# A change to a kernel

A Trainium2 kernel in raw Bass. Each change is traced through the code before it is run; then its result is given, and at the end why.

## The kernel

This version passes the check below. Parts that the changes do not touch are left out, as marked.

~~~python
from contextlib import ExitStack
import concourse.bass as bass
from concourse import mybir
P = 128
F32 = mybir.dt.float32
BF16 = mybir.dt.bfloat16
I32 = mybir.dt.int32
U32 = mybir.dt.uint32
ALU = mybir.AluOpType
ACT = mybir.ActivationFunctionType
AX_X = mybir.AxisListType.X
S, D, H, HD = 2048, 256, 16, 64
L = 1601
E, FF = 8, 512
EPS = 1e-5
DT = D // P
KT = -(-L // P)
LP = KT * P
ST = S // P
PAIRS = H // 2
QC = 512
CH = S // QC
QT = QC // P
VW = 2 * HD + 1
BLOCKS = 2 * CH
LAG = 2
PRING = 4
QK_UNITS = 8
# ... lines 29 to 32 left out
class Plan:
    def __init__(self, kt):
        self.kt = kt
        self.gsize = [2] * (kt // 2) + [1] * (kt % 2)
        self.groups = len(self.gsize)
        self.pool_groups = (1, self.groups // 2 + 1)
        self.dve_groups = tuple(m for m in range(self.groups) if m not in self.pool_groups)
# ... lines 40 to 70 stand in the diff
    def row_block(self, s):
        i, m = divmod(s, self.groups)
        return i + 1 if m == self.groups - 2 else None
    def hook_slot(self, k):
        return self.groups * (1 + k // 2) + (0, 2)[k % 2]
    def v_tiles(self, v):
        return range(4 * v, min(4 * v + 4, self.kt))
    def unit_block(self, u):
        kind, c = divmod(u, 4)
# ... lines 80 to 92 left out
def need(eng, sem, index, per, count, least=0):
    if isinstance(index, int):
        if per * index + count > 0:
            eng.wait_ge(sem, per * index + count)
    else:
        assert per * least + count > 0
        eng.wait_ge(sem, index * per + count)
def hi_half(ap):
    return ap.bitcast(BF16)
def build(nc, x, ctx_in, length, g, b, w_pairs, b_pairs, bv_cols, wo, bo, gate, w_exp, rope, keypos, consts, out):
    o_dram = nc.dram_tensor("attention_out", [S, H * HD], F32, kind="Internal").ap()
    x_slots = nc.dram_tensor("expert_inputs", [MT * P, 2 * D], BF16, kind="Internal").ap()
    y_slots = nc.dram_tensor("expert_outputs", [MT * P, D], F32, kind="Internal").ap()
    with ExitStack() as whole:
        def sem(name):
            return whole.enter_context(nc.semaphore(name))
        def maker(stack):
            def sb(name, shape, dt=F32):
                return stack.enter_context(nc.sbuf_tensor(name, shape, dt))
            def pb(name, shape, dt=F32):
                return stack.enter_context(nc.psum_tensor(name, shape, dt))
            return sb, pb
        sb, _ = maker(whole)
# ... lines 116 to 118 left out
        ident_b = sb("ident_b", [P, P], BF16)
# ... lines 120 to 125 left out
        with ExitStack() as upto_attend:
            sb, _ = maker(upto_attend)
            XH = sb("XH", [P, DT, S], BF16)
            XL = sb("XL", [P, DT, S], BF16)
            CHI = sb("CHI", [P, DT, LP], BF16)
            CLO = sb("CLO", [P, DT, LP], BF16)
# ... lines 132 to 138 left out
            bqk = sb("bqk", [P, 2])
# ... lines 140 to 143 left out
def prepare(nc, sem, maker, have):
# ... lines 145 to 149 left out
    w32, w_hi, w_lo, bqk, w_loaded, w_hi_made, w_lo_made = (have[k] for k in (
        "w32", "w_hi", "w_lo", "bqk", "w_loaded", "w_hi_made", "w_lo_made"))
    XH, XL, CHI, CLO, ropeq, ropek, invalid, validc, ident_b, eps_col, ident = (have[k] for k in (
        "XH", "XL", "CHI", "CLO", "ropeq", "ropek", "invalid", "validc", "ident_b", "eps_col", "ident"))
    NT = KT + ST
    with ExitStack() as ctx:
        sb, pb = maker(ctx)
# ... lines 157 to 164 left out
        groups = [(r, t, min(t + GN, z)) for r, (a, z) in enumerate(rounds) for t in range(a, z, GN)]
# ... lines 166 to 204 left out
        turns = [(CHI, CLO, d, t, min(4, KT - t), 0) for t in range(0, KT, 4) for d in range(DT)]
        turns += [(XH, XL, d, t, min(4, ST - t), KT) for t in range(0, ST, 4) for d in range(DT)]
        C_TURNS = sum(at == 0 for *_, at in turns)
        with nc.Block() as block:
# ... lines 209 to 228 left out
            def _(act):
# ... lines 230 to 254 left out
                for n, (r, t, z) in enumerate(groups[:C_GROUPS]):
                    for j in range(t, z):
                        ins = act.activation(Z[:, j, :], Z[:, j, :], ACT.Identity, scale=rstd[:, n, j - t:j - t + 1],
                                             bias=shift[:, n, j - t:j - t + 1])
# ... lines 259 to 275 left out
            def _(dve):
# ... lines 277 to 305 left out
                def mask(n):
                    hi, lo, d, t, k, at = turns[n]
# ... lines 308 to 310 left out
                def low(n):
                    hi, lo, d, t, k, at = turns[n]
                    dve.wait_ge(hi_made, n + 1)
                    dve.tensor_tensor(lo[:, d, t * P:(t + k) * P], T32[:, n % NS, 0:k * P],
                                      hi[:, d, t * P:(t + k) * P], ALU.subtract).then_inc(lo_made, 1)
# ... lines 316 to 343 left out
            def _(pool):
# ... lines 345 to 353 left out
                pool.tensor_tensor(w_lo[:], w32[:], w_hi[:], ALU.subtract).then_inc(w_lo_made, 1)
# ... lines 355 to 382 left out
def attend(nc, sem, maker, have):
    XH, XL, CHI, CLO, ropeq, ropek, invalid, validc, ident_b = (have[k] for k in (
        "XH", "XL", "CHI", "CLO", "ropeq", "ropek", "invalid", "validc", "ident_b"))
    w_pairs, b_pairs, o_dram = (have[k] for k in ("w_pairs", "b_pairs", "o_dram"))
    w32, w_hi, w_lo, bqk, w_loaded, w_hi_made, w_lo_made = (have[k] for k in (
        "w32", "w_hi", "w_lo", "bqk", "w_loaded", "w_hi_made", "w_lo_made"))
    length = have["length"].unsqueeze(0)
    with ExitStack() as ctx:
        sb, pb = maker(ctx)
        Q1 = [sb(f"Q1_{a}", [P, S], BF16) for a in range(2)]
# ... lines 393 to 401 stand in the diff
        by_cos = sb("by_cos", [P, QC])
        by_sin = sb("by_sin", [P, QC])
        turned_raw = sb("turned_raw", [P, QC])
        turned = sb("turned", [P, 2, QC])
# ... lines 406 to 412 stand in the diff
        o_sum = sb("o_sum", [P, QT, HD])
# ... lines 414 to 437 stand in the diff
        rden_made = sem("rden_made")
        o_summed = sem("o_summed")
        o_made = sem("o_made")
# ... lines 441 to 446 stand in the diff
            program(PAIRS - 1, True)
        with nc.Block() as block:
            @block.tensor
            def _(pe):
                def program(pl):
                    def project(pair, u, least=0):
# ... lines 453 to 463 stand in the diff
                            steps = [(w, z, d) for d in range(DT) for w, z in ((w_hi, hi), (w_hi, lo), (w_lo, hi))]
                            for j, (w, z, d) in enumerate(steps):
                                ins = pe.matmul(pj[:, 0:n], w[:, kind, d, :], z[:, d, cols], start=j == 0, stop=j == len(steps) - 1)
                        else:
                            for k, t in enumerate(pl.v_tiles(u - QK_UNITS)):
                                steps = [(z, w, d) for d in range(DT) for z, w in ((CHI, w_hi), (CHI, w_lo), (CLO, w_hi))]
# ... lines 470 to 477 stand in the diff
                        if m == 0:
# ... lines 479 to 503 stand in the diff
                        a, _ = set_of(i)
                        if s in (0, pl.groups * CH):
# ... lines 506 to 512 left out
                        for j, (n, t) in enumerate(pl.tiles_of(s)):
                            hi = hi_half(prob[:, s % PRING, j, :])
                            for qt in range(QT):
                                at = (qt % 2) * VW
                                pe.matmul(pv[:, qt // 2, at:at + VW], hi[:, 2 * qt * P + 1:2 * (qt + 1) * P:2], VV[a][:, t, :],
                                          start=t == 0 and qt % 2 == 0, stop=False, skip_group_check=True)
# ... lines 519 to 555 stand in the diff
                for_key_count(pe, length, program)
            @block.scalar
            def _(act):
                def program(pl):
# ... lines 560 to 595 stand in the diff
                        if 0 <= k - QK_UNITS < pl.v_units:
# ... lines 597 to 607 stand in the diff
                        act.activation(o_raw[:, i % 2, :, :].rearrange("p (b t) v -> p b t v", b=2),
                                       pv[:, :, 0:2 * VW].rearrange("p b (t v) -> p b t v", t=2), ACT.Copy).then_inc(o_copied, 1)
# ... lines 610 to 636 stand in the diff
                            evacuate(0, k)
                        if 0 <= k - QK_UNITS < pl.v_units:
# ... lines 639 to 645 stand in the diff
                for_key_count(act, length, program)
            @block.vector
            def _(dve):
# ... lines 649 to 655 stand in the diff
                        kind, cols, n = pl.unit_block(u)
                        need(dve, cos_done, pair, QK_UNITS, u + 1, least)
                        need(dve, sin_done, pair, QK_UNITS, u + 1, least)
                        need(dve, qk_lo_made, pair, QK_UNITS, u - 1, least)
                        if kind == 0:
                            dve.tensor_tensor(turned[:, u % 2, 0:n], by_cos[:, 0:n], by_sin[:, 0:n], ALU.add).then_inc(turn_done, 1)
                            return
                        dve.tensor_tensor(turned_raw[:, 0:n], by_cos[:, 0:n], by_sin[:, 0:n], ALU.add).then_inc(raw_done, 1)
                        need(dve, raw_done, pair, 4, u - 4 + 1, least)
                        if u == 4:
                            dve.tensor_copy(key0[:], turned_raw[:, 0:1]).then_inc(key0_made, 1)
                            need(dve, key0_made, pair, 1, 1, least)
                        dve.scalar_tensor_tensor(out=turned[:, u % 2, 0:n], in0=invalid[:, cols], scalar=key0[:, 0:1],
# ... lines 669 to 694 stand in the diff
                        need(dve, o_copied, p, BLOCKS, i + 1 + 1)
# ... lines 696 to 722 stand in the diff
                    for k in range(pl.units + 2):
                        if 0 <= k - QK_UNITS < pl.v_units:
                            v_lo(0, k - QK_UNITS)
                        if 0 <= k - 2 < QK_UNITS:
# ... lines 727 to 737 stand in the diff
                for_key_count(dve, length, program)
            @block.gpsimd
            def _(pool):
                def program(pl):
                    def split_weights(pair, least=0):
                        need(pool, w_hi_made, pair, 1, 1, least)
                        pool.tensor_tensor(w_lo[:], w32[:], w_hi[:], ALU.subtract).then_inc(w_lo_made, 1)
                    def sines(pair, u, least=0):
                        kind, cols, n = pl.unit_block(u)
                        need(pool, swapped[u % 4], pair, 64 * 2, 64 * (u // 4 + 1), least)
                        need(pool, turn_done, pair, QK_UNITS, u, least)
                        pool.tensor_tensor(by_sin[:, 0:n], q32s[:, u % 4, 0:n], (ropeq, ropek)[kind][:, 1, cols], ALU.mult).then_inc(sin_done, 1)
                    def qk_lo(pair, u, least=0):
                        kind, cols, n = pl.unit_block(u)
# ... lines 752 to 765 stand in the diff
                        need(pool, rden_made, p, BLOCKS, i + 1)
                        pool.tensor_tensor(o_sum[:], o_raw[:, i % 2, :, 0:HD], o_raw[:, i % 2, :, HD:2 * HD], ALU.add).then_inc(o_summed, 1)
                        need(pool, o_summed, p, BLOCKS, i + 1)
                        need(pool, o_stored[i % 2], p, 16 * BLOCKS // 2, 16 * (i // 2 + 1))
                        pool.tensor_tensor(o_out[:, i % 2, :, :], o_sum[:], rden[:, i % 2, :].unsqueeze(2).to_broadcast([P, QT, HD]),
                                           ALU.mult).then_inc(o_made, 1)
# ... lines 772 to 778 stand in the diff
                        for s in range(LAG, BLOCKS * pl.groups + LAG):
                            slot(p, s, last)
                            if not last:
                                if s == pl.groups - 1:
                                    split_weights(p + 1, 1)
                                for k in range(pl.units + 2):
                                    if s == pl.hook_slot(k):
                                        hooks(p + 1, k, 1)
                    pool.sem_inc(o_made, 2)
                    for k in range(QK_UNITS + 3):
                        if 0 <= k - 1 < QK_UNITS:
# ... lines 790 to 795 stand in the diff
                for_key_count(pool, length, program)
            @block.sync
            def _(sp):
# ... lines 799 to 805 stand in the diff
                                sp.dma_start(q32s[a:a + 32, u % 4, 0:n], q32[z:z + 32, u % 4, 0:n]).then_inc(swapped[u % 4], 16)
                    def load_q(pair, a):
                        need(sp, qk_lo_made, pair, QK_UNITS, 4, 0 if isinstance(pair, int) else 1)
                        r = slice(a * HD, (a + 1) * HD)
                        sp.dma_start(Q1[a][0:HD, :], next_hi[0][r, :]).then_inc(q_loaded[a], 16)
                        sp.dma_start(Q1[a][HD:P, :], next_hi[0][r, :]).then_inc(q_loaded[a], 16)
# ... lines 812 to 822 stand in the diff
                    def store(p, i):
# ... lines 824 to 826 left out
                        sp.dma_start(rows[:, :, bass.ds(p * P + a * HD, HD)], o_out[:, i % 2, :, :]).then_inc(o_stored[i % 2], 16)
# ... lines 828 to 846 left out
                    for i in range(2):
                        sp.sem_inc(o_stored[i], 16)
# ... lines 849 to 859 left out
def experts(nc, sem, maker, have):
    x, gate, w_exp, o_dram, out, wo_hi, wo_lo, bob = (have[k] for k in (
        "x", "gate", "w_exp", "o_dram", "out", "wo_hi", "wo_lo", "bob"))
    ident, ident_b, eps_col, rank8, cst, x_slots, y_slots, zeroed = (have[k] for k in (
        "ident", "ident_b", "eps_col", "rank8", "cst", "x_slots", "y_slots", "zeroed"))
    with ExitStack() as both:
        sb, _ = maker(both)
# ... lines 867 to 873 left out
def project_out(nc, sem, maker, have):
# ... lines 875 to 880 left out
    with ExitStack() as ctx:
        sb, pb = maker(ctx)
# ... lines 883 to 911 left out
        with nc.Block() as block:
# ... lines 913 to 919 left out
            def _(act):
# ... lines 921 to 926 left out
                for step in range(STEPS):
                    t = step
                    if t < ST:
# ... lines 930 to 932 left out
                        act.activation(OH[:, t % 2, :, :], ot[t % 2][:].rearrange("p b k c -> p (b k) c"), ACT.Copy).then_inc(oh_made, 1)
                    t = step - 2
                    if 0 <= t < ST:
                        act.wait_ge(mv_made, t + 1)
                        act.activation(std[:, t % 2:t % 2 + 1], mv[:, t % 2, 1:2], ACT.Sqrt, bias=eps_col[:]).then_inc(sd_made, 1)
                    t = step - 4
                    if 0 <= t < ST:
# ... lines 940 to 942 left out
                        act.activation(YF[:, t % 2, :, :], yt[:, 0:DT, :], ACT.Copy).then_inc(yf_made, 1)
# ... lines 944 to 1036 left out
    cst, rank8, ident_b, x_slots, y_slots, zeroed = (have[k] for k in ("cst", "rank8", "ident_b", "x_slots", "y_slots", "zeroed"))
    at = P + KT + E
# ... lines 1039 to 1046 left out
        sb, pb = maker(ctx)
# ... lines 1048 to 1060 left out
        slot = sb("slot", [P, 2, ST], U32)
# ... lines 1062 to 1085 left out
        py = [pb(f"py{i}", [P, 512]) for i in range(2)]
# ... lines 1087 to 1124 left out
                def turn(q, tiles_, last):
                    for j in tiles_:
                        if not last or j + 2 < tiles_.stop:
                            load(j + 2, q)
                        store(j - 1, q)
# ... lines 1130 to 1156 left out
                def turn(q, tiles_, last):
                    for j in tiles_:
                        silu(j, q)
                        results(j - 1, q)
# ... lines 1161 to 1272 left out
                def low(i, q=0):
                    need(dve, hid_made, q, TURN, i + 1 + 1)
                    dve.tensor_tensor(hid_lo[:, i % 2, :], hid[:, i % 2, :], hi_half(hid[:, i % 2, :])[:, 1::2],
                                      ALU.subtract).then_inc(hid_lo_made, 1)
# ... lines 1277 to 1280 left out
                def turn(q, tiles_, last):
                    for j in tiles_:
                        turn_low(j - 1, q)
                        hidden(j, q)
                        if not last or j + 1 < tiles_.stop:
                            turn_x(j + 1, q)
                        low(j, q)
# ... lines 1288 to 1351 left out
                def turn(q, tiles_, last):
                    def owner_of(j):
                        return pe.value_load(owner[0:1, bass.ds(q * TURN + j, 1)], min_val=0, max_val=E - 1)
                    before, mine = owner_of(0), owner_of(1)
                    for j in tiles_:
                        up(mine, 0, j, q)
                        turn_hidden(j - 1, q)
                        up(mine, 1, j, q)
                        if not last or j + 1 < tiles_.stop:
                            turn_x(j + 1, q)
                        down(before, j - 1, q)
                        if j + 1 < tiles_.stop:
                            before, mine = mine, owner_of(j + 1)
# ... lines 1365 to 1389 left out
    order = np.concatenate([np.arange(0, HD, 2), np.arange(1, HD, 2)])
    cols = (np.arange(H)[:, None] * HD + order[None, :]).reshape(-1)
# ... lines 1392 to 1406 left out
    key = np.arange(LP, dtype=np.float32)
# ... lines 1408 to 1425 left out
~~~

## The check

Each version is built for the chip and then run in the instruction-level simulator with its race detector on. The run must end, and the outputs must be finite and agree with the reference within bounds. A version can fail by a data race, a semaphore race, a deadlock, NaN or inf, wrong values, a read of memory that it has not written, or a refusal by the build. The simulator fills memory that was never written with NaN and refuses most reads of bytes that still belong to an earlier tile.

## Change 1, to the kernel above

~~~diff
--- before.py
+++ after.py
@@ -40,31 +40,37 @@
         self.kc = kt * P // 4
         self.v_units = -(-kt // 4)
         self.units = QK_UNITS + self.v_units
-        if kt * P <= 3 * 512:
-            self.width = -(-kt * P // 3)
-            self.parts = [[min(j * self.width, kt * P - self.width)] for j in range(3)]
-            self.part_slots = 3
-        else:
-            self.width = -(-L // 4)
-            self.parts = [[2 * h * self.width, (2 * h + 1) * self.width] for h in range(2)]
-            self.part_slots = 1
-        self.block_parts = QT * len(self.parts)
-        order = [m % self.groups for m in range(-2, self.groups - 2)]
-        each = [self.block_parts // self.groups] * self.groups
-        for j in sorted(range(self.groups), key=lambda j: order[j] not in self.pool_groups)[:self.block_parts % self.groups]:
-            each[j] += 1
-        self.parts_at = [list(range(sum(each[:j]), sum(each[:j + 1]))) for j in range(self.groups)]
+        self.pad = self.units % 2
+        self.lead = self.units + self.pad
+        self.turns = BLOCKS * kt + self.lead
+        self.first_part = self.groups - 6
+        self.places = [self.placed(last) for last in (False, True)]
+    def placed(self, last):
+        place, at = {}, self.lead
+        for s in range(BLOCKS * self.groups + LAG):
+            for n, t in self.tiles_of(s):
+                place["tile", n] = at
+                at += 1
+            for u in range(self.units):
+                if s == self.hook_slot(u) and not last:
+                    place["unit", u] = at
+                    at += 1
+        return place
+    def tile_place(self, n, last):
+        return self.places[last]["tile", n]
+    def unit_place(self, u):
+        return self.places[False]["unit", u]
+    def v_before(self, place):
+        for v in range(self.v_units):
+            if self.unit_place(QK_UNITS + v) == place - 2:
+                return v
+        return None
     def tiles_of(self, s):
         i, m = divmod(s, self.groups)
         return [(self.kt * i + 2 * m + j, 2 * m + j) for j in range(self.gsize[m])]
     def parts_of(self, s):
         i, m = divmod(s, self.groups)
-        ahead, at = (2, m - self.groups + 2) if m >= self.groups - 2 else (1, m + 2)
-        return [(i + ahead, n // len(self.parts), n % len(self.parts)) for n in self.parts_at[at]]
-    def part_banks(self, qt, h):
-        n = len(self.parts[h])
-        first = (len(self.parts) * qt + h) % self.part_slots * n
-        return range(first, first + n)
+        return [(i + 1 + (self.first_part + qt < 0), qt) for qt in range(QT) if (self.first_part + qt) % self.groups == m]
     def column_block(self, s):
         i, m = divmod(s, self.groups)
         return i + 1 if m == self.groups - 3 else None
@@ -393,9 +399,11 @@
         Q2 = [sb(f"Q2_{a}", [HD + 1, S], BF16) for a in range(2)]
         K1 = [sb(f"K1_{a}", [P, LP], BF16) for a in range(2)]
         K2 = [sb(f"K2_{a}", [HD + 1, LP], BF16) for a in range(2)]
+        KD = [sb(f"KD_{a}", [P, LP // 2], BF16) for a in range(2)]
         VV = [sb(f"VV_{a}", [P, KT, VW], BF16) for a in range(2)]
         next_hi = [sb("next_q_hi", [P, S], BF16), sb("next_k_hi", [P, LP], BF16)]
         next_lo = [sb("next_q_lo", [P, S], BF16), sb("next_k_lo", [P, LP], BF16)]
+        next_kd = sb("next_kd", [P, LP // 2], BF16)
         next_v = sb("next_v", [P, 2, KT, VW], BF16)
         q32 = sb("q32", [P, 4, QC])
         q32s = sb("q32s", [P, 4, QC])
@@ -406,7 +414,8 @@
         key0 = sb("key0", [P, 1])
         prob = sb("prob", [P, PRING, 2, QC])
         prob_lo = sb("prob_lo", [P, PRING, 2, QC], BF16)
-        part_max = sb("part_max", [P, 2, QT, 3])
+        above = sb("above", [P, 2, 2, LP // 4])
+        part_max = sb("part_max", [P, 2, QT])
         max_col = sb("max_col", [P, QT], BF16)
         o_raw = sb("o_raw", [P, 2, QT, VW])
         rden = sb("rden", [P, 2, QT])
@@ -414,24 +423,24 @@
         o_out = sb("o_out", [P, 2, QT, HD])
         sc = [pb(f"sc{i}", [P, QC]) for i in range(2)]
         pv = pb("pv", [P, 2, 512])
-        mx = pb("mx", [P, 3, 512])
-        pj = pb("pj", [P, 512])
-        pj_ready = sem("pj_ready")
-        pj_read_act = sem("pj_read_act")
+        mx_first = pb("mx_first", [P, 2, 512])
+        mx_diff = pb("mx_diff", [P, 2, 512])
+        unit_ready = sem("unit_ready")
+        sc_read = sem("sc_read")
         swapped = [sem(f"swapped{i}") for i in range(4)]
         cos_done, sin_done, raw_done, turn_done = sem("cos_done"), sem("sin_done"), sem("raw_done"), sem("turn_done")
         key0_made = sem("key0_made")
-        qk_hi_made, qk_lo_made = sem("qk_hi_made"), sem("qk_lo_made")
-        v_hi_made, v_lo_made = sem("v_hi_made"), sem("v_lo_made")
+        qk_hi_made, qk_lo_made, kd_made = sem("qk_hi_made"), sem("qk_lo_made"), sem("kd_made")
+        v_lo_made = sem("v_lo_made")
         q_loaded = [sem("q_loaded0"), sem("q_loaded1")]
         k_loaded = [sem("k_loaded0"), sem("k_loaded1")]
         v_loaded = [sem("v_loaded0"), sem("v_loaded1")]
         ones_made = sem("ones_made")
         scores_ready = sem("scores_ready")
-        exp_done = sem("exp_done")
         lo_dve, lo_pool = sem("lo_dve"), sem("lo_pool")
         pv_done = sem("pv_done")
         part_ready = sem("part_ready")
+        above_made = sem("above_made")
         part_read = sem("part_read")
         col_made, row_ready, row_made = sem("col_made"), sem("row_ready"), sem("row_made")
         o_copied = sem("o_copied")
@@ -441,6 +450,11 @@
         o_stored = [sem("o_stored0"), sem("o_stored1")]
         def set_of(block_):
             return block_ // CH % 2, block_ % CH
+        def unit_read(eng, pl, pair, u, least=0):
+            if isinstance(pair, int):
+                eng.wait_ge(sc_read, u + 1)
+            else:
+                need(eng, sc_read, pair, pl.turns, pl.unit_place(u) + 1 - pl.turns, least)
         def body(program, loop_engine):
             with loop_engine.Fori(0, PAIRS - 1) as p:
                 program(p, False)
@@ -453,11 +467,19 @@
                         if u == 0:
                             need(pe, w_hi_made, pair, 1, 1, least)
                             need(pe, w_lo_made, pair, 1, 1, least)
-                            need(pe, v_lo_made, pair, pl.v_units, 0, least)
-                        elif u <= QK_UNITS:
-                            need(pe, pj_read_act, pair, QK_UNITS, u, least)
+                        if isinstance(pair, int):
+                            place = u
+                            if u >= 2:
+                                pe.wait_ge(sc_read, u - 1)
+                            if u >= QK_UNITS + 2:
+                                pe.wait_ge(v_lo_made, u - QK_UNITS - 1)
                         else:
-                            need(pe, v_lo_made, pair, pl.v_units, u - QK_UNITS, least)
+                            place = pl.unit_place(u)
+                            need(pe, sc_read, pair, pl.turns, place - 1 - pl.turns, least)
+                            v = pl.v_before(place)
+                            if v is not None:
+                                need(pe, v_lo_made, pair, pl.v_units, v + 1, least)
+                        pj = sc[place % 2]
                         if u < QK_UNITS:
                             kind, cols, n = pl.unit_block(u)
                             hi, lo = ((XH, XL), (CHI, CLO))[kind]
@@ -470,8 +492,8 @@
                                 for j, (z, w, d) in enumerate(steps):
                                     ins = pe.matmul(pj[:, k * P:(k + 1) * P], z[:, d, t * P:(t + 1) * P], w[:, 2, d, :],
                                                     start=j == 0, stop=j == len(steps) - 1)
-                        ins.then_inc(pj_ready, 1)
-                    def scores(p, s):
+                        ins.then_inc(unit_ready, 1)
+                    def scores(p, s, last):
                         i, m = divmod(s, pl.groups)
                         a, c = set_of(i)
                         q = slice(c * QC, (c + 1) * QC)
@@ -479,25 +501,36 @@
                             need(pe, row_made, p, BLOCKS, i + 1)
                         for n, t in pl.tiles_of(s):
                             k = slice(t * P, (t + 1) * P)
-                            need(pe, exp_done, p, BLOCKS * pl.kt, n + 1)
-                            pe.matmul(sc[n % 2][:], K1[a][:, k], Q1[a][:, q], start=True, stop=False)
-                            pe.matmul(sc[n % 2][:], K2[a][:, k], Q2[a][:, q], start=False, stop=True).then_inc(scores_ready, 1)
-                    def part(p, b_, qt, h):
+                            place = pl.tile_place(n, last)
+                            need(pe, sc_read, p, pl.turns, place - 1)
+                            v = None if last else pl.v_before(place)
+                            if v is not None:
+                                need(pe, v_lo_made, p, pl.v_units, pl.v_units + v + 1)
+                            if s < LAG and n < 2:
+                                need(pe, v_lo_made, p, pl.v_units, pl.v_units)
+                            pe.matmul(sc[place % 2][:], K1[a][:, k], Q1[a][:, q], start=True, stop=False)
+                            pe.matmul(sc[place % 2][:], K2[a][:, k], Q2[a][:, q], start=False, stop=True).then_inc(scores_ready, 1)
+                    def part(p, b_, qt):
                         a, c = set_of(b_)
-                        if c == 0 and qt == 0 and h == 0:
+                        n = QT * b_ + qt
+                        if c == 0 and qt == 0:
                             need(pe, q_loaded[a], p, 48, 48 * (1 + b_ // BLOCKS))
-                            need(pe, k_loaded[a], p, 48, 48 * (1 + b_ // BLOCKS))
-                        if qt == 0 and h == 0:
+                            need(pe, k_loaded[a], p, 64, 64 * (1 + b_ // BLOCKS))
+                        if qt == 0:
                             need(pe, row_made, p, BLOCKS, b_)
-                        need(pe, part_read, p, BLOCKS * pl.block_parts, pl.block_parts * b_ + len(pl.parts) * qt + h + 1)
-                        for bank, k0 in zip(pl.part_banks(qt, h), pl.parts[h]):
-                            ins = pe.matmul(mx[:, bank, 0:pl.width], Q1[a][:, c * QC + qt * P:c * QC + (qt + 1) * P],
-                                            K1[a][:, k0:k0 + pl.width], start=True, stop=True)
+                        need(pe, above_made, p, BLOCKS * QT, n)
+                        need(pe, part_read, p, BLOCKS * QT, n)
+                        cols = slice(c * QC + qt * P, c * QC + (qt + 1) * P)
+                        for h in range(2):
+                            keys = slice(h * pl.kc, (h + 1) * pl.kc)
+                            pe.matmul(mx_diff[:, h, 0:pl.kc], Q1[a][HD:P, cols], KD[a][HD:P, keys], start=True, stop=True)
+                            ins = pe.matmul(mx_first[:, h, 0:pl.kc], Q1[a][0:HD, cols], K1[a][0:HD, keys], start=True, stop=True)
                         ins.then_inc(part_ready, 1)
                     def max_row(p, b_):
+                        need(pe, above_made, p, BLOCKS * QT, QT * (b_ + 1))
                         need(pe, col_made, p, BLOCKS, b_ + 1)
                         for qt in range(QT):
-                            ins = pe.matmul(mx[0:1, 0, qt * P:(qt + 1) * P], max_col[:, qt:qt + 1], ident_b[:], start=True, stop=True)
+                            ins = pe.matmul(mx_diff[0:1, 0, qt * P:(qt + 1) * P], max_col[:, qt:qt + 1], ident_b[:], start=True, stop=True)
                         ins.then_inc(row_ready, 1)
                     def times_v(p, s):
                         i, m = divmod(s, pl.groups)
@@ -519,37 +552,31 @@
                                 ins = pe.matmul(pv[:, qt // 2, at + HD:at + VW], prob_lo[:, s % PRING, j, qt * P:(qt + 1) * P],
                                                 VV[a][:, t, HD:VW], start=False, stop=t == pl.kt - 1, skip_group_check=True)
                         ins.then_inc(pv_done, 1)
-                    def slot_scores(p, s, last):
+                    def slot(p, s, last):
                         if not (last and s >= BLOCKS * pl.groups):
-                            scores(p, s)
-                    def slot(p, s, last):
+                            scores(p, s, last)
+                        if s >= LAG:
+                            times_v(p, s - LAG)
+                        for u in range(pl.units):
+                            if not last and s == pl.hook_slot(u):
+                                project(p + 1, u, 1)
+                        for b_, qt in pl.parts_of(s):
+                            if not (last and b_ >= BLOCKS):
+                                part(p, b_, qt)
                         if pl.row_block(s) is not None and not (last and pl.row_block(s) >= BLOCKS):
                             max_row(p, pl.row_block(s))
-                        behind = pl.row_block(s) is not None
-                        if behind:
-                            slot_scores(p, s, last)
-                        for n, (b_, qt, h) in enumerate(pl.parts_of(s)):
-                            if not (last and b_ >= BLOCKS):
-                                part(p, b_, qt, h)
-                            if n == 0 and not behind:
-                                slot_scores(p, s, last)
-                        if s >= LAG:
-                            times_v(p, s - LAG)
                     def pair(p, last):
                         for s in range(LAG, BLOCKS * pl.groups + LAG):
                             slot(p, s, last)
-                            for u in range(pl.units):
-                                if not last and s == pl.hook_slot(u):
-                                    project(p + 1, u, 1)
                     pe.sem_inc(pv_done, PRING)
                     for u in range(pl.units):
                         project(0, u)
                     pe.wait_ge(ones_made, 2)
-                    for n in range(pl.block_parts):
-                        part(0, 0, n // len(pl.parts), n % len(pl.parts))
+                    for qt in range(QT):
+                        part(0, 0, qt)
                     max_row(0, 0)
-                    for b_, qt, h in pl.parts_of(-2) + pl.parts_of(-1):
-                        part(0, b_, qt, h)
+                    for b_, qt in pl.parts_of(-1):
+                        part(0, b_, qt)
                     for s in range(LAG):
                         slot(0, s, False)
                     body(pair, pe)
@@ -560,36 +587,39 @@
                     def load_weights(pair, least=0):
                         need(act, w_lo_made, pair, 1, 0, least)
                         act.dma_start(w32[:], w_pairs[bass.ds(pair, 1)].rearrange("a p k c n -> p (a k) c n")).then_inc(w_loaded, 16)
-                        need(act, pj_read_act, pair, QK_UNITS, 0, least)
+                        need(act, sc_read, pair, pl.turns, pl.lead - pl.turns, least)
                         act.dma_start(bqk[:], b_pairs[bass.ds(pair, 1)].rearrange("a p k -> p (a k)")).then_inc(w_loaded, 16)
                     def split_weights(pair, least=0):
                         need(act, w_loaded, pair, 32, 32, least)
-                        need(act, pj_ready, pair, pl.units, 0, least)
+                        need(act, unit_ready, pair, pl.units, 0, least)
                         act.activation(w_hi[:], w32[:], ACT.Copy).then_inc(w_hi_made, 1)
+                    def unit_bank(pair, u):
+                        return sc[(u if isinstance(pair, int) else pl.unit_place(u)) % 2]
                     def evacuate(pair, u, least=0):
                         kind, cols, n = pl.unit_block(u)
-                        need(act, pj_ready, pair, pl.units, u + 1, least)
+                        need(act, unit_ready, pair, pl.units, u + 1, least)
                         need(act, swapped[u % 4], pair, 64 * 2, 64 * (u // 4), least)
                         need(act, turn_done, pair, QK_UNITS, u - 3, least)
-                        act.activation(q32[:, u % 4, 0:n], pj[:, 0:n], ACT.Identity,
-                                       bias=bqk[:, kind:kind + 1]).then_inc(pj_read_act, 1)
+                        act.activation(q32[:, u % 4, 0:n], unit_bank(pair, u)[:, 0:n], ACT.Identity,
+                                       bias=bqk[:, kind:kind + 1]).then_inc(sc_read, 1)
                     def qk_hi(pair, u, least=0):
                         kind, cols, n = pl.unit_block(u)
                         need(act, turn_done, pair, QK_UNITS, u + 1, least)
                         if u in (0, 4):
                             for a in range(2):
-                                need(act, (q_loaded, k_loaded)[kind][a], pair, 48, 0, least)
+                                need(act, (q_loaded, k_loaded)[kind][a], pair, (48, 64)[kind], 0, least)
                         act.activation(next_hi[kind][:, cols], turned[:, u % 2, 0:n], ACT.Copy).then_inc(qk_hi_made, 1)
                     def v_hi(pair, v, least=0):
                         ts = pl.v_tiles(v)
-                        need(act, pj_ready, pair, pl.units, QK_UNITS + v + 1, least)
+                        pj = unit_bank(pair, QK_UNITS + v)
+                        need(act, unit_ready, pair, pl.units, QK_UNITS + v + 1, least)
                         if v == 0:
                             for a in range(2):
                                 need(act, v_loaded[a], pair, 16, 0, least)
-                        for a in range(2):
-                            ins = act.activation(next_v[:, a, ts[0]:ts[-1] + 1, HD:2 * HD],
-                                                 pj[:, 0:len(ts) * P].rearrange("p (t c) -> p t c", c=P)[:, :, a * HD:(a + 1) * HD], ACT.Copy)
-                        ins.then_inc(v_hi_made, 1)
+                        hi = [act.activation(next_v[:, a, ts[0]:ts[-1] + 1, HD:2 * HD],
+                                             pj[:, 0:len(ts) * P].rearrange("p (t c) -> p t c", c=P)[:, :, a * HD:(a + 1) * HD], ACT.Copy)
+                              for a in range(2)]
+                        hi[1].then_inc(sc_read, 2 if v == pl.v_units - 1 and pl.pad else 1)
                     def hooks(pair, k, least=0):
                         if 0 <= k - 2 < QK_UNITS:
                             qk_hi(pair, k - 2, least)
@@ -597,11 +627,17 @@
                             v_hi(pair, k - QK_UNITS, least)
                         if k < QK_UNITS:
                             evacuate(pair, k, least)
-                    def exps(p, s):
+                    def exps(p, s, last):
                         need(act, pv_done, p, BLOCKS * pl.groups, s + 1)
                         for j, (n, t) in enumerate(pl.tiles_of(s)):
                             need(act, scores_ready, p, BLOCKS * pl.kt, n + 1)
-                            act.activation(prob[:, s % PRING, j, :], sc[n % 2][:], ACT.Exp, scale=HD ** -0.5).then_inc(exp_done, 1)
+                            act.activation(prob[:, s % PRING, j, :], sc[pl.tile_place(n, last) % 2][:], ACT.Exp,
+                                           scale=HD ** -0.5).then_inc(sc_read, 1)
+                    def rise(p, b_, qt):
+                        n = QT * b_ + qt
+                        need(act, part_ready, p, BLOCKS * QT, n + 1)
+                        need(act, part_read, p, BLOCKS * QT, n - 1)
+                        act.activation(above[:, n % 2, :, 0:pl.kc], mx_diff[:, :, 0:pl.kc], ACT.Relu).then_inc(above_made, 1)
                     def copy_out(p, i):
                         need(act, pv_done, p, BLOCKS * pl.groups, pl.groups * (i + 1) + PRING)
                         need(act, o_made, p, BLOCKS, i + 1)
@@ -610,27 +646,29 @@
                     def max_row(p, b_):
                         a, c = set_of(b_)
                         need(act, row_ready, p, BLOCKS, b_ + 1)
-                        act.activation(Q2[a][HD:HD + 1, c * QC:(c + 1) * QC], mx[0:1, 0, :], ACT.Copy, scale=-1.0).then_inc(row_made, 1)
+                        act.activation(Q2[a][HD:HD + 1, c * QC:(c + 1) * QC], mx_diff[0:1, 0, :], ACT.Copy, scale=-1.0).then_inc(row_made, 1)
                     def slot(p, s, last):
                         i, m = divmod(s, pl.groups)
+                        if not (last and s >= BLOCKS * pl.groups):
+                            exps(p, s, last)
+                        if m == 1 and s > pl.groups:
+                            copy_out(p, i - 1)
+                        if not last:
+                            if s == LAG:
+                                load_weights(p + 1, 1)
+                            if s == pl.groups - 1:
+                                split_weights(p + 1, 1)
+                            for k in range(pl.units + 2):
+                                if s == pl.hook_slot(k):
+                                    hooks(p + 1, k, 1)
+                        for b_, qt in pl.parts_of(s):
+                            if not (last and b_ >= BLOCKS):
+                                rise(p, b_, qt)
                         if pl.row_block(s) is not None and not (last and pl.row_block(s) >= BLOCKS):
                             max_row(p, pl.row_block(s))
-                        if not (last and s >= BLOCKS * pl.groups):
-                            exps(p, s)
-                        if m == 1 and s > pl.groups:
-                            copy_out(p, i - 1)
                     def pair(p, last):
                         for s in range(LAG, BLOCKS * pl.groups + LAG):
                             slot(p, s, last)
-                            if not last:
-                                if s == LAG:
-                                    load_weights(p + 1, 1)
-                                if s == pl.groups - 1:
-                                    split_weights(p + 1, 1)
-                                for k in range(pl.units + 2):
-                                    if s == pl.hook_slot(k):
-                                        hooks(p + 1, k, 1)
-                    act.sem_inc(exp_done, 2)
                     act.sem_inc(o_copied, 1)
                     for k in range(pl.units + 1):
                         if k < QK_UNITS:
@@ -639,7 +677,11 @@
                             v_hi(0, k - QK_UNITS)
                         if 0 <= k - 3 < QK_UNITS:
                             qk_hi(0, k - 3)
+                    for qt in range(QT):
+                        rise(0, 0, qt)
                     max_row(0, 0)
+                    for b_, qt in pl.parts_of(-1):
+                        rise(0, b_, qt)
                     for s in range(LAG):
                         slot(0, s, False)
                     body(pair, act)
@@ -649,7 +691,7 @@
                 def program(pl):
                     def cosines(pair, u, least=0):
                         kind, cols, n = pl.unit_block(u)
-                        need(dve, pj_read_act, pair, QK_UNITS, u + 1, least)
+                        unit_read(dve, pl, pair, u, least)
                         need(dve, turn_done, pair, QK_UNITS, u, least)
                         dve.tensor_tensor(by_cos[:, 0:n], q32[:, u % 4, 0:n], (ropeq, ropek)[kind][:, 0, cols], ALU.mult).then_inc(cos_done, 1)
                     def turn(pair, u, least=0):
@@ -669,26 +711,25 @@
                                                  in1=turned_raw[:, 0:n], op0=ALU.mult, op1=ALU.add).then_inc(turn_done, 1)
                     def v_lo(pair, v, least=0):
                         ts = pl.v_tiles(v)
-                        need(dve, v_hi_made, pair, pl.v_units, v + 1, least)
+                        unit_read(dve, pl, pair, QK_UNITS + v, least)
+                        pj = sc[(QK_UNITS + v if isinstance(pair, int) else pl.unit_place(QK_UNITS + v)) % 2]
                         for a in range(2):
                             ins = dve.tensor_tensor(next_v[:, a, ts[0]:ts[-1] + 1, 0:HD],
                                                     pj[:, 0:len(ts) * P].rearrange("p (t c) -> p t c", c=P)[:, :, a * HD:(a + 1) * HD],
                                                     next_v[:, a, ts[0]:ts[-1] + 1, HD:2 * HD], ALU.subtract)
                         ins.then_inc(v_lo_made, 1)
-                    def hooks(pair, k, least=0):
-                        if 0 <= k - 1 < QK_UNITS:
-                            cosines(pair, k - 1, least)
-                    def part(p, b_, qt, h):
-                        need(dve, part_ready, p, BLOCKS * pl.block_parts, pl.block_parts * b_ + len(pl.parts) * qt + h + 1)
-                        dve.tensor_reduce(part_max[:, b_ % 2, qt, h:h + 1], mx[:, pl.part_banks(qt, h)[0]:pl.part_banks(qt, h)[-1] + 1, 0:pl.width],
-                                          mybir.AxisListType.XY, ALU.max).then_inc(part_read, 1)
+                    def part(p, b_, qt):
+                        n = QT * b_ + qt
+                        need(dve, above_made, p, BLOCKS * QT, n + 1)
+                        dve.tensor_tensor_reduce(above[:, n % 2, :, 0:pl.kc], mx_first[:, :, 0:pl.kc], above[:, n % 2, :, 0:pl.kc],
+                                                 1.0, -3e38, ALU.add, ALU.max, part_max[:, b_ % 2, qt:qt + 1]).then_inc(part_read, 1)
                     def max_column(p, b_):
-                        need(dve, part_read, p, BLOCKS * pl.block_parts, pl.block_parts * (b_ + 1) + pl.part_slots)
+                        need(dve, part_read, p, BLOCKS * QT, QT * (b_ + 1))
                         need(dve, row_ready, p, BLOCKS, b_)
-                        dve.tensor_reduce(max_col[:], part_max[:, b_ % 2, :, 0:len(pl.parts)], AX_X, ALU.max).then_inc(col_made, 1)
-                    def low(p, s):
+                        dve.tensor_copy(max_col[:], part_max[:, b_ % 2, :]).then_inc(col_made, 1)
+                    def low(p, s, last):
                         g = pl.gsize[s % pl.groups]
-                        need(dve, exp_done, p, BLOCKS * pl.kt, pl.tiles_of(s)[-1][0] + 1 + 2)
+                        need(dve, sc_read, p, pl.turns, pl.tile_place(pl.tiles_of(s)[-1][0], last) + 1)
                         dve.tensor_tensor(prob_lo[:, s % PRING, 0:g, :], prob[:, s % PRING, 0:g, :],
                                           hi_half(prob[:, s % PRING, 0:g, :])[:, :, 1::2], ALU.subtract).then_inc(lo_dve, 1)
                     def inverse(p, i):
@@ -696,27 +737,26 @@
                         dve.reciprocal(rden[:, i % 2, :], o_raw[:, i % 2, :, 2 * HD]).then_inc(rden_made, 1)
                     def slot(p, s, last):
                         i, m = divmod(s, pl.groups)
-                        for b_, qt, h in pl.parts_of(s):
+                        if m in pl.dve_groups and not (last and s >= BLOCKS * pl.groups):
+                            low(p, s, last)
+                        if m == 1 and s > pl.groups:
+                            inverse(p, i - 1)
+                        if not last:
+                            for k in range(pl.units + 2):
+                                if s == pl.hook_slot(k) and 0 <= k - 1 < QK_UNITS:
+                                    cosines(p + 1, k - 1, 1)
+                                if s == pl.hook_slot(k) + 1 and 0 <= k - 1 < QK_UNITS:
+                                    turn(p + 1, k - 1, 1)
+                                if s == pl.hook_slot(k) and 0 <= k - QK_UNITS < pl.v_units:
+                                    v_lo(p + 1, k - QK_UNITS, 1)
+                        for b_, qt in pl.parts_of(s):
                             if not (last and b_ >= BLOCKS):
-                                part(p, b_, qt, h)
+                                part(p, b_, qt)
                         if pl.column_block(s) is not None and not (last and pl.column_block(s) >= BLOCKS):
                             max_column(p, pl.column_block(s))
-                        if m in pl.dve_groups and not (last and s >= BLOCKS * pl.groups):
-                            low(p, s)
-                        if m == 1 and s > pl.groups:
-                            inverse(p, i - 1)
                     def pair(p, last):
                         for s in range(LAG, BLOCKS * pl.groups + LAG):
                             slot(p, s, last)
-                            if not last:
-                                for k in range(pl.units + 2):
-                                    if s == pl.hook_slot(k):
-                                        hooks(p + 1, k, 1)
-                                    if s == pl.hook_slot(k) + 1 and 0 <= k - 1 < QK_UNITS:
-                                        turn(p + 1, k - 1, 1)
-                                    if s == pl.hook_slot(k) + 1 and 0 <= k - QK_UNITS < pl.v_units:
-                                        v_lo(p + 1, k - QK_UNITS, 1)
-                    dve.sem_inc(part_read, pl.part_slots)
                     for a in range(2):
                         dve.memset(K2[a][HD:HD + 1, :], 1.0).then_inc(ones_made, 1)
                         dve.tensor_copy(next_v[:, a, :, 2 * HD], validc[:])
@@ -727,11 +767,11 @@
                             turn(0, k - 2)
                         if 0 <= k - 1 < QK_UNITS:
                             cosines(0, k - 1)
-                    for n in range(pl.block_parts):
-                        part(0, 0, n // len(pl.parts), n % len(pl.parts))
+                    for qt in range(QT):
+                        part(0, 0, qt)
                     max_column(0, 0)
-                    for b_, qt, h in pl.parts_of(-2) + pl.parts_of(-1):
-                        part(0, b_, qt, h)
+                    for b_, qt in pl.parts_of(-1):
+                        part(0, b_, qt)
                     for s in range(LAG):
                         slot(0, s, False)
                     body(pair, dve)
@@ -752,14 +792,22 @@
                         need(pool, qk_hi_made, pair, QK_UNITS, u + 1, least)
                         pool.tensor_tensor(next_lo[kind][:, cols], turned[:, u % 2, 0:n], next_hi[kind][:, cols],
                                           ALU.subtract).then_inc(qk_lo_made, 1)
-                    def low(p, s):
+                    def key_rise(pair, least=0):
+                        need(pool, qk_hi_made, pair, QK_UNITS, QK_UNITS, least)
+                        for a in range(2):
+                            need(pool, k_loaded[a], pair, 64, 0, least)
+                        pool.tensor_tensor(next_kd[:, 0:2 * pl.kc], next_hi[1][:, 2 * pl.kc:4 * pl.kc], next_hi[1][:, 0:2 * pl.kc],
+                                           ALU.subtract).then_inc(kd_made, 1)
+                    def low(p, s, last):
                         g = pl.gsize[s % pl.groups]
-                        need(pool, exp_done, p, BLOCKS * pl.kt, pl.tiles_of(s)[-1][0] + 1 + 2)
+                        need(pool, sc_read, p, pl.turns, pl.tile_place(pl.tiles_of(s)[-1][0], last) + 1)
                         pool.tensor_tensor(prob_lo[:, s % PRING, 0:g, :], prob[:, s % PRING, 0:g, :],
                                            hi_half(prob[:, s % PRING, 0:g, :])[:, :, 1::2], ALU.subtract).then_inc(lo_pool, 1)
                     def hooks(pair, k, least=0):
                         if 0 <= k - 2 < QK_UNITS:
                             qk_lo(pair, k - 2, least)
+                        if k - 2 == QK_UNITS - 1:
+                            key_rise(pair, least)
                         if 0 <= k - 1 < QK_UNITS:
                             sines(pair, k - 1, least)
                     def output(p, i):
@@ -772,7 +820,7 @@
                     def slot(p, s, last):
                         i, m = divmod(s, pl.groups)
                         if m in pl.pool_groups and not (last and s >= BLOCKS * pl.groups):
-                            low(p, s)
+                            low(p, s, last)
                         if m == 1 and s > pl.groups:
                             output(p, i - 1)
                     def pair(p, last):
@@ -790,6 +838,7 @@
                             sines(0, k - 1)
                         if 0 <= k - 3 < QK_UNITS:
                             qk_lo(0, k - 3)
+                    key_rise(0)
                     for s in range(LAG):
                         slot(0, s, False)
                     body(pair, pool)
@@ -799,7 +848,7 @@
                 def program(pl):
                     def swap(pair, u, least=0):
                         kind, cols, n = pl.unit_block(u)
-                        need(sp, pj_read_act, pair, QK_UNITS, u + 1, least)
+                        unit_read(sp, pl, pair, u, least)
                         for h in range(2):
                             for k in range(2):
                                 a, z = HD * h + 32 * k, HD * h + 32 * (1 - k)
@@ -812,11 +861,13 @@
                         sp.dma_start(Q2[a][0:HD, :], next_lo[0][r, :]).then_inc(q_loaded[a], 16)
                     def load_k(pair, a):
                         need(sp, qk_lo_made, pair, QK_UNITS, 8, 0 if isinstance(pair, int) else 1)
+                        need(sp, kd_made, pair, 1, 1, 0 if isinstance(pair, int) else 1)
                         n = pl.kt * P
                         r = slice(a * HD, (a + 1) * HD)
                         sp.dma_start(K1[a][0:HD, 0:n], next_hi[1][r, 0:n]).then_inc(k_loaded[a], 16)
                         sp.dma_start(K1[a][HD:P, 0:n], next_lo[1][r, 0:n]).then_inc(k_loaded[a], 16)
                         sp.dma_start(K2[a][0:HD, 0:n], next_hi[1][r, 0:n]).then_inc(k_loaded[a], 16)
+                        sp.dma_start(KD[a][HD:P, 0:n // 2], next_kd[r, 0:n // 2]).then_inc(k_loaded[a], 16)
                     def load_v(pair, a):
                         need(sp, v_lo_made, pair, pl.v_units, pl.v_units, 0 if isinstance(pair, int) else 1)
                         sp.dma_start(VV[a][:, 0:pl.kt, :], next_v[:, a, 0:pl.kt, :]).then_inc(v_loaded[a], 16)
~~~

### Trace

1. Hunks in order.
 - Plan: `pad`, `lead`, `turns`, `placed`, `tile_place`, `unit_place`, `v_before` and a new `parts_of` replace the old parts and bank tables.
 - Buffers: KD, next_kd and `above` are added, and part_max shrinks. In PSUM, `mx` and `pj` become `mx_first` and `mx_diff`.
 - Semaphores: `unit_ready`, `sc_read`, `kd_made` and `above_made` come in; `pj_*`, `exp_done` and `v_hi_made` go.
 - PE: `project` and `scores` share the two `sc` banks by place parity. `part` makes two half-row products, and slot order changes.
 - ACT: evacuations, V and exps all increment `sc_read`. `rise` is new.
 - DVE: `tensor_tensor_reduce` replaces the reductions, and `v_lo` moves to the hook slot.
 - Pool: `key_rise`. SP: a fourth K load, with count 64.

2. PSUM space and operands.
 - sc takes 2 banks, pv 2, mx_first 2 and mx_diff 2, so 8 in all, which the Trainium skill gives as the total.
 - At kt=13, `kc` = 416 columns, inside one 512-column fp32 bank.
 - `mx_diff` uses rows 64..127 of both operands and `mx_first` rows 0..63. They are different row tiles in different banks, so the row-tile hazard does not arise.
 - The DVE instruction has one PSUM input (`mx_first`) and one SBUF input (`above`), which is legal.
 - SBUF growth is about 11 KiB; the full total cannot be formed from the printed lines.

3. Who writes KD before its first read?
 - `key_rise` waits qk_hi_made 8 and writes next_kd[0:2kc] from columns below 4kc = kt*P.
 - SP waits kd_made and copies rows into `KD[a][HD:P, ...]`.
 - `part` waits k_loaded 64, the sum of four DMAs of 16. Only rows HD:P are read.
 - next_kd reuse waits k_loaded 64*pair. This closes.

4. The max arithmetic. first + relu(second - first) is the larger of the two halves. The bf16 rounding of the difference only perturbs the subtracted maximum, which cancels in the softmax ratio. No value fault is seen.

5. mx banks, kt=13, groups=7, first_part=1. Parts sit at m=1..4, the column at 4 and the row at 5.
 - Part n waits above_made n and part_read n, so both earlier readers are done.
 - `rise` n waits part_read n-1 before reusing `above[:, n % 2]`.
 - max_row waits all four rises, and the next qt==0 part waits row_made b_. Every mx access is ordered.
 - Engine order: PE issues part in slot s, ACT rises in slot s, DVE reduces in slot s. No circular wait appears.

6. sc banks, kt=13. v_units=4, units=12, pad=0, lead=12, turns=8*13+12=116.
 - Prologue: unit 2 waits sc_read 1, and unit 10 also waits v_lo_made 1. Tile 0 has place 12 and waits sc_read 11 and v_lo_made 4.
 - In the loop, u=0 has hook_slot 7. Its place follows the tiles of slot 7, and ACT runs exps(7) then evacuate(0), the same order.
 - Tile 104 (first of the next pair) has place 12+104+12 = 128 = 116+12, agreeing with the next trip's base. Parity is kept since 116 is even.
 - A V bank is also read by DVE; `v_before(place)` guards place+2. This plan closes.

7. Does the same count hold when `pad` is 1? `Plan` takes kt as a parameter. The removed branch `if kt * P <= 3 * 512:` served kt of at most 12, and `parts_of(-1)` is non-empty only below six groups, so shorter plans are meant. Take kt=12: groups=6, v_units=3, units=11, pad=1, lead=12, turns=108.
 - Prologue: ten increments of 1, then `hi[1].then_inc(sc_read, 2 if v == pl.v_units - 1 and pl.pad else 1)`, which gives 12 = lead. Tile 0 has place 12. Consistent.
 - In the loop, the last unit u=10 is at slot 6*(1+5)+0 = 36. `placed` does `at += 1` after it; nothing adds pad there. ACT still adds 2.

8. Numbers for that. Let the last unit have place x.
 - After v_hi, sc_read is x+2, though only places 0..x are read.
 - Tile x+1 goes to the other bank and tile x+2 to the unit's bank, after v_lo.
 - Tile x+3 shares the bank of x+1. PE waits `place - 1` = x+2, already met before the exp of x+1.
 - Can another wait save it? After scores, PE's times_v waits the low of group s-2, and part waits the rise of the previous part, issued in slot s-1 or earlier. Neither orders the exp of the immediately preceding slot's first tile against the new matmul.
 - So PE may write a bank that ACT is reading, which the Trainium skill's PSUM page calls a collision when both touch the same bank and quadrant.

9. Same offset in `low`: it waits sc_read of its last tile's place + 1, which is now met one exp early. DVE or Pool can read `prob` while ACT is still writing it.
 - At the pair boundary, tile 96 has place 12+96+11 = 119, while the next trip numbers tile 0 as 12+108 = 120. Tile 99 is at place 122, bank 0; the next trip's tile 4 is at place 16, also bank 0. It waits 108+15 = 123. The count after tile 98 is 12+96+12+3 = 123, so tile 99 may still be unread. The race repeats there.

10. Does the check run such a plan? The body of `for_key_count` and the length used are left out. With a length that selects kt=13, steps 5 and 6 close everything traced. With an odd v_units, step 8 fails.

11. Other waits: load_weights waits turns*p + lead, so all evacuations that read bqk are done. split_weights waits unit_ready, so all projections that read w_hi are done. `sc_read` is incremented by ACT alone, in place order, so its counts are unambiguous apart from the pad.

12. Forecast. The only fault found is the pad, which is counted in `sc_read` and `turns` but not in `placed`. It leaves PE against ACT on an sc bank, and DVE or Pool against ACT on `prob`, unordered for plans with odd unit counts. The full-length plan looks sound. A data race is the likelier result if the check exercises a shorter key count, as the pad code and the old branch suggest.

Verdict before the run: it fails with a data race (chance of passing: 45 in 100).

### Result

The version failed with a data race.

~~~text
RaceCondition: Single-core race (core 0)
WRITE(prob) without proper synchronization with prior op READ(prob) which is Pool instruction #73, but this WRITE is only synchronized with Pool instructions through #72.
Prior Instruction I-22163 :  PL TensorTensor wait:S[sc_read]>=R[Pool_tmp_22160] out=[dt.bfloat16@prob_lo_set+3072:[[4096, 128], [1, 1024]]] in=[dt.float32@prob_set+3072:[[4096, 128], [1, 1024]], dt.bfloat16@prob_set+6145:[[8192, 128], [2, 1024]]] op=AluOpType.subtract  update:S[lo_pool]++1
Current Instruction I-14557 : ACT Activation wait:S[scores_ready]>=R[Activation_tmp_14554] out=[dt.float32@prob_set+3584:[[4096, 128], [1, 512]]] in=[dt.float32@sc0_set:[[512, 128], [1, 512]], 0, 0.125, 0] func=ActivationFunctionType.Exp  update:S[sc_read]++1
~~~

## Trying a fix

Step 9, resting on steps 7 and 8: offset 3072 is ring slot 3 of `prob`, and the exp at 3584 is its `j` = 1. Pool's `sc_read` wait passed one exp early. This fits `groups` 5: `low(0, 31)`, just after the last unit's slot 30.

~~~diff
--- before.py
+++ after.py
@@ -55,5 +55,5 @@
                 if s == self.hook_slot(u) and not last:
                     place["unit", u] = at
-                    at += 1
+                    at += 1 + (self.pad if u == self.units - 1 else 0)
         return place
     def tile_place(self, n, last):
~~~

With the last unit at x, the next tile gets x+2 and waits for `sc_read` x+1, which only `v_hi` supplies; `v_before` adds the wait for `v_lo`. Later tiles and `low` count every exp. The next pair's tile 0 becomes `turns + lead` in both numberings, with even parity. No space is added. The remaining risk is a second fault in the shorter plan or in left-out SP waits, hidden until now. Chance of passing: 84 in 100.

The patched version passed the check.

The arithmetic above makes the counts agree for `pad` 0 and `pad` 1, and the check finds no race in the plans that it exercises, which the printed lines do not name; the patched version was not run on a chip. The patch cures the fault, adds no wait instruction and gives up no part of the change. It does move banks: the first tile after the last unit now takes that unit's bank, so it is this tile that waits for `v_hi` and `v_lo`. The message prints neither `kt` nor the block position: `groups` 5 with slot 31 is a fit, and `kt` 12 with slot 43 would fit the same ring slot. The one place table also serves PE's bank waits, so no second line needs mending.

## Why change 1 failed

The rule comes from the code: a wait on a shared count must ask for more than the sum of the increments before the awaited instruction's own, in the order in which ACT issues them. A larger count orders more, and is safe only where it is still reached without the waiter. A padding increment must therefore be counted for everything that ACT issues after it; here the table left it out.

Before the change, `low` waited on `exp_done`, which the printed lines raised once per exp after a starting 2, so units and pad could not shift it.

A chip would be harmed: the semaphore really is met early, so `prob_lo` can be taken from half-written probabilities.

The trace in hindsight. Steps 7 to 9 decided it, and they hold on recount: step 7 for the unequal advance, step 9 for the pair that was reported. The pair-boundary sums of step 9 (119 against 120, and 123 twice) hold as well.

Step 10 left open whether the check runs a plan with `pad` 1, because `for_key_count` and the length are left out. The result settles that doubt, since with `pad` 0 the counts agree and this overlap has no cause.

The second effect, in step 8 and at the pair boundary of step 9, is PE writing an `sc` bank that ACT still reads. No run reported it. The patched version does not have it, since the corrected place moves those waits too.

To carry over. When several kinds of work share one semaphore and waits are computed from a place table, sum the increments actually issued against the table, up to each awaited instruction and over a whole loop trip, for every plan variant, including those with a padding increment.
